# A change to a kernel

A Trainium2 kernel in raw Bass. Each change is traced through the code before it is run; then its result is given, and at the end why.

## The inputs

From the reference program:

~~~python
kernel_name = 'mk_adaln_ffn_d4_seqx_r8_746b77'
~~~

The reference program's inputs, by name, type and shape:

~~~text
x: float32 [64, 32, 512]
itok_B_8_3872: int32 [64]
itok_B_1_14: int32 [64]
itok_B_0_7: int32 [64]
itok_B_9_3973: int32 [64]
L0_cond_log_dt: float32 [32]
L0_cond_C: float32 [32, 64, 2]
L0_cond_log_A_real: float32 [32, 64]
L0_cond_A_imag: float32 [32, 64]
L0_cond_D: float32 [32]
L0_ffn_weight_fp8: float8_e4m3fn [512, 512]
L0_ffn_weight_scale: float32 [1]
L1_cond_weight: float32 [16, 512, 512]
L1_ffn_w1: float32 [1376, 512]
L1_ffn_w2: float32 [1376, 512]
L1_ffn_w3: float32 [512, 1376]
L2_cond_W: float32 [512, 512]
L2_cond_Wr: float32 [8, 512]
L2_cond_A: float32 [8, 16, 512]
L2_cond_B: float32 [8, 512, 16]
L2_ffn_Wq: float32 [64, 512]
L2_ffn_Wr: float32 [48, 64]
L2_ffn_aux_keys: float32 [128, 64]
L2_ffn_aux_values: float32 [128, 512]
L2_ffn_Wvd: float32 [32, 512]
L2_ffn_Wvu: float32 [512, 32]
L2_ffn_Wu1: float32 [128, 512]
L2_ffn_bu1: float32 [128]
L2_ffn_Wu2: float32 [1, 128]
L2_ffn_bu2: float32 [1]
L2_ffn_gate_w1: float32 []
L2_ffn_gate_bias: float32 []
L2_ffn_log_rel: float32 [128]
L3_cond_conv_w: float32 [1, 1, 5]
L3_ffn_W: float32 [512, 512]
L3_ffn_b: float32 [512]
L3_ffn_A: float32 [512, 32]
L3_ffn_Bmat: float32 [32, 512]
L3_ffn_LiMEs: float32 [8, 32]
~~~

## The kernel

This version passes the check below. Parts that the changes do not touch are left out, as marked.

~~~python
import numpy as np
import concourse.bass as bass
from concourse import mybir
from contextlib import ExitStack
f32 = mybir.dt.float32
f16 = mybir.dt.float16
bf16 = mybir.dt.bfloat16
i32 = mybir.dt.int32
u8 = mybir.dt.uint8
u16 = mybir.dt.uint16
ALU = mybir.AluOpType
ACT = mybir.ActivationFunctionType
AX = mybir.AxisListType
P = 128
NB, S, D = 64, 32, 512
TOK = NB * S
DC = D // P
TB = 4
TW = TOK // TB
NT = TW // P
TT = TOK // P
MODES = 64
LA, LC = 16, 32
PAD = P
KROW = PAD + D
GH = 2
HG = S // GH
ADAPT = 16
GB = 4
GX = 8
NGR = (NB + ADAPT * (GB - 1)) // GB
HID = 1376
HCH = [min(P, HID - P * c) for c in range((HID + P - 1) // P)]
NH = len(HCH)
E, R = 8, 16
BOT, RDIM, NSLOT, VB = 64, 48, 128, 32
RANK = 32
BLK = 64
HALF = 1408
SENT = 6
CMULT = LC + LA
ANCH = TOK // 2
# ... lines 43 to 46 left out
BOUNDS = ((NF4[:-1] + NF4[1:]) * np.float32(0.5)).astype(np.float32)
STEPS = (NF4[1:] - NF4[:-1]).astype(np.float32)
STEEP = 2.0 ** 40
ROUND = float(1.5 * 2 ** 23)
# ... lines 51 to 53 left out
TWO_PI = 2 * np.pi
PI_A = float(np.float32(6.28125))
PI_B = float(np.float32(np.round((TWO_PI - 6.28125) * 2 ** 21) / 2 ** 21))
PI_C = float(np.float32(TWO_PI - 6.28125 - PI_B))
C_ID = 0
C_MUL = C_ID + P
C_IOTA = C_MUL + CMULT
C_L = C_IOTA + P
C_PCOL = C_L + DC
C_BND = C_PCOL + 1
C_COLS = C_BND + len(BOUNDS)
def constants():
    c = np.zeros((P, C_COLS), np.float32)
    c[:, C_ID:C_ID + P] = np.eye(P)
    c[:, C_MUL:C_MUL + CMULT] = np.concatenate([np.arange(LC), LC * np.arange(LA)])
    c[:, C_IOTA:C_IOTA + P] = np.arange(P)
    p = np.arange(P)[:, None]
    c[:, C_L:C_L + DC] = np.arange(DC) * P + p
    c[:, C_PCOL] = np.arange(P)
    c[:, C_BND:] = -BOUNDS * np.float32(STEEP)
    diag = (np.arange(NB)[:, None] == (np.arange(TOK) // S)[None, :]).astype(np.float32)
    return c, diag
def build(nc, A, out):
    ctx = ExitStack()
    with ctx:
        def sb(name, shape, dt=f32):
            return ctx.enter_context(nc.sbuf_tensor(name, shape, dt))
        ps = ctx.enter_context(nc.psum_tensor("ps", [P, 8, 512], f32))
        kpad = nc.dram_tensor("kpad", [S, KROW], f32, kind="Internal")
        xkeep = nc.dram_tensor("xkeep", [P, DC, TOK], f32, kind="Internal")
        X = sb("X", [P, DC, TOK])
        Yp = sb("Yp", [P, DC * TOK + GB * S])
        Up = sb("Up", [P, DC, TOK + (GB - 1) * S])
        yf = Yp[:, 0:DC * TOK]
        Y = yf.rearrange("p (c n) -> p c n", c=DC)
        uf = Up[:, :, :].rearrange("p c n -> p (c n)")
        uc = uf[:, 0:DC * TOK].rearrange("p (c n) -> p c n", c=DC)
        T = sb("T", [P, 2, GH, D])
# ... lines 92 to 96 left out
        def chunk(wf, c):
            return wf[:, c * DC * P:c * DC * P + DC * HCH[c]].rearrange("p (k h) -> p k h", k=DC)
# ... lines 99 to 108 left out
        NTR = LC + 2 * LA
# ... lines 110 to 122 left out
        NS = len(strips)
# ... lines 124 to 143 left out
        NWS, WSINC = 3, [16, 32, 16]
        WS = [[w3f[:, o + c * D:o + (c + 1) * D] for c in range(k)] for o, k in ((DC * D, DC), (2 * DC * D, DC - 1), (0, DC))]
        WS[1].append(w1f[:, (NH - 3) * DC * P:(NH - 2) * DC * P])
        NG = 4
        gslot = ps[:, 0:NG, :].rearrange("p b (c n) -> p b c n", c=DC)
        l2w = w2f[:, 0:2048].rearrange("p (c o) -> p c o", c=DC)
        rawf = raw[:, :, :].rearrange("p a b -> p (a b)")
# ... lines 151 to 153 left out
        l2b = tail[:, 1024:1536]
        l2q = tail[:, 1536:1792].rearrange("p (c o) -> p c o", c=DC)
        wvd = tail[:, 1920:2048].rearrange("p (c o) -> p c o", c=DC)
        avT = acc[:, 0:512].rearrange("p (c o) -> p c o", c=DC)
        wvu = acc[0:VB, 512:1024]
        v1 = acc[0:VB, 1024:1024 + NSLOT]
        bm2 = rawf[0:2 * RANK, 2048:2560]
        l2r = sb("l2r", [P, DC, E])
        rq48 = sb("rq48", [BOT, RDIM])
        kk = sb("kk", [BOT + 1, 2 * NSLOT])
        akT = kk[:, NSLOT:]
        bu1 = sb("bu1", [P, 1])
        wu2 = sb("wu2", [P, 1])
        gsc = sb("gsc", [P, 3])
        lan_i = sb("lan_i", [P, TT], i32)
        lan = sb("lan", [P, TT])
        lbias = sb("lbias", [P, TT, E])
        b3 = sb("b3", [P, DC])
        b8 = sb("b8", [P, E])
        lim = sb("lim", [E, RANK])
        limT = sb("limT", [RANK, E])
        lim2 = sb("lim2", [E, 2 * RANK])
        cw = sb("cw", [P, 5])
        lc_i = sb("lc_i", [P, 1], i32)
        ilen = sb("ilen", [P, 2])
        sg = [yf[:, (DC * TOK // TW - 2 + i) * TW:(DC * TOK // TW - 1 + i) * TW] for i in range(2)]
        in_y = [yf[:, i * TW:(i + 1) * TW] for i in range(DC * TOK // TW - 2)]
        in_x = [X[:, i // TB, i % TB * TW:(i % TB + 1) * TW] for i in range(DC * TB)]
        in_t = [tf[:, i * TW:(i + 1) * TW] for i in range(4)]
        UPS = [(tb, c) for pair in range(0, TB, 2) for c in range(NH) for tb in (pair, pair + 1)]
        DOWNS = [(tb, c) for tb in range(TB) for c in range(NH)]
        in_u = [Up[:, i % DC, i // DC * TW:(i // DC + 1) * TW] for i in range(2 * DC)]
        RING = len(in_y) + len(in_x) + len(in_t) + len(in_u)
        T_FIRST = RING - len(in_t)
        slots, kept_x, after = {}, [], {}
# ... lines 189 to 205 left out
        X_FIRST = min(UPS.index(n) for n in kept_x)
        X_LAST = max(DOWNS.index(n) for n in kept_x)
        free = [0]
        def cut(n, parts=P):
            a = free[0]
            free[0] += n
            assert free[0] <= DC * TOK
            return uf[0:parts, a:a + n]
        def tiles(n, k, parts=P):
            return cut(n * k, parts).rearrange("p (t k) -> p t k", t=n)
# ... lines 216 to 230 left out
        PR = w1f[:, 0:TT * NSLOT].rearrange("p (t k) -> p t k", t=TT)
        PT = w1f[:, 2048:4096]
        SL, ZA, YM = 0, RANK, 2 * RANK
# ... lines 234 to 236 left out
        zt = w2f[0:YM, 0:TOK]
# ... lines 238 to 244 left out
        wT = w3f[0:E, 2048:3072]
        ysm = w3f[hi64, 3072:3072 + 4 * 40].rearrange("p (a b) -> p a b", a=4)
        l3w = w3f[:, 3584:5632].rearrange("p (c o) -> p c o", c=DC)
        yd = yf[hi64, 0:TOK]
        G = yf[:, TOK:2 * TOK]
        tmp = [yf[:, 2 * TOK + i * TW:2 * TOK + (i + 1) * TW] for i in range(2)]
        zp = [yf[0:YM, 2 * TOK + (2 + i) * TW:2 * TOK + (3 + i) * TW] for i in range(2)]
        results = [region[:, i * TW:(i + 1) * TW] for region, k in
                   ((w1f, 4), (tf, 4), (rawf, 4), (yf[:, 3 * TOK + 2 * TW:], 2), (vf, 2)) for i in range(k)]
        zg = yf[0:2 * E, 3 * TOK:3 * TOK + TOK // 2]
        var = sb("var", [P, TT, 2])
        lv = sb("lv", [P, TT])
        lvs = sb("lvs", [P, 2])
        lrn = sb("lrn", [P, TT])
        den = sb("den", [P, TT])
        gq = sb("gq", [P, 6, TT])
        s = {}
        for n in """g_xs d_nrm m_ready m_used g_nrm d_xs p_w16 a_rk a_v2 p_rke a_kk g_pad d_wz p_va a_va p_lgt a_lgt l_l3 a_w16 d_w16 d_ak d_rmx a_fo g_x2 l_cst l_s4 l_s5 l_w0 l_u l_x l_len l_ids l_kpa l_kpb l_keep l_back l_strip0 l_strip1 l_strip2 l_strip3 l_strip4 l_raw0 l_raw1 l_wa0 l_wa1 l_wa2 l_late l_prep l_l3w
                l_sml l_diag l_bm l_out d_sl
                v_step d_ones d_zp0 d_ang a_ang d_pp p_k d_k d_w0 p_conv d_conv p_ffn0 d_x1
                d_oneh p_ord d_ord p_ad ad_out  d_dq p_qt a_qt p_gu a_silu d_h p_down d_x2
                p_prep a_v1 p_v2 p_lg d_gl a_ge d_gate p_ha a_ha p_gx d_hg p_c2 a_c2 g_xc
                p_tr d_st p_q a_q p_gup a_gu p_lr a_lr p_sc d_am a_pr a_lv p_lv a_sg d_un a_gt
                d_pn p_pt a_pt p_aux d_x3 p_za a_zt d_yd d_ys a_yg d_gex p_gb a_g d_zg p_sl d_mx g_mx d_lg3 a_e3 d_th a_mk
                d_w3 p_wt a_wt p_pm d_zp p_o d_o""".split():
            s[n] = ctx.enter_context(nc.semaphore(n))
        block = ctx.enter_context(nc.Block())
        UNITS = [(1, c) for c in range(NH)] + [(3, q) for q in range(4)]
        NU = len(UNITS)
        LEV = len(BOUNDS)
        PARTS = LEV * NU
        NCV, NF0, NAD = 10, 28, 57
        UP_A = 17
        BANKS0 = [4, 5, 0, 1, 2, 3]
        BANKS_AUX = [6, 7, 4, 5]
        BANKS3 = [4, 5, 6, 7, 2, 3]
        QB = np.cumsum([0] + [2 if k == 1 else (NH + 3) // 4 for k, _ in UNITS]).tolist()
        K_CONV = [min(max(g - 4, 0), NCV) for g in range(HG)]
        K_FFN0 = [NCV + min(2 * (n + 1), NF0) for n in range(TB * DC)]
        AD_LAST = K_FFN0[-1] + NAD
        K_AD = [K_FFN0[-1] + (a + 1) * NAD // ADAPT for a in range(ADAPT)]
        W12 = LEV * NH
        K_UP = [AD_LAST - (-(W12 - AD_LAST) * (n + 1) // UP_A) if n < UP_A else
# ... lines 288 to 290 left out
        def normed(eng, u):
            if u == 0:
                eng.wait_ge(s["g_nrm"], 1)
            else:
                eng.wait_ge(s["d_nrm"], u)
        QBANK = [6 + i % 2 if i < QB[2] else 4 + i % 4 for i in range(QB[NU])]
        def free_bank(i):
            return max([j + 1 for j in range(i) if QBANK[j] == QBANK[i]], default=0)
        def parts_of(K, i, first=0):
            return range(K[i - 1] if i else first, K[i])
        def units_between(a, b):
            return [u for u in range(NU) if a < LEV * (u + 1) <= b]
        def turns_ffn0(n):
            return units_between(K_FFN0[n - 3] if n >= 3 else 0, K_FFN0[n - 2]) if n >= 2 else []
        def turns_ad(a):
            if a == 0:
                return []
            return units_between(K_AD[a - 2] if a >= 2 else K_FFN0[-1], K_AD[a - 1]) + (
                units_between(K_AD[a - 1], K_AD[a]) if a == ADAPT - 1 else [])
        def turns_up(n):
            late = [u for u in units_between(AD_LAST, PARTS)]
            at = {u: min(next(i for i in range(RING) if K_UP[i] >= LEV * (u + 1)) + (1 if u == NU - 2 else 2), RING - 1)
                  for u in late}
            return [u for u in late if at[u] == n]
        def unit_shape(u):
            return (HCH[UNITS[u][1]], 2 * D) if UNITS[u][0] == 1 else (P, HALF)
        def acc_of(u):
            return acc if u % 2 == 0 else tf if u >= 3 else acc_early
        def banks_before(u):
            return QB[u - 1] if u >= 2 else 0
# ... lines 321 to 341 left out
        def down_bank(tb):
            return 4 - 4 * (tb % 2)
        def tok(tb):
            return slice(tb * TW, (tb + 1) * TW)
        def tile(tb, t):
            return slice(tb * TW + t * P, tb * TW + (t + 1) * P)
        @block.sync
        def _(sp):
# ... lines 350 to 407 left out
            def keep(tb):
                sp.wait_ge(s["d_x1"], (tb + 1) * DC)
                sp.dma_start(xkeep.ap()[:, :, tok(tb)], X[:, :, tok(tb)]).then_inc(s["l_keep"], 16)
            def load_adapter(a):
                w = a % NWS
                if w == 1:
                    sp.dma_start(w3f[:, 2 * DC * D:2 * DC * D + (DC - 1) * D].rearrange("p (c o) -> p c o", c=DC - 1),
                                 A["wa"][a][0:(DC - 1) * P, :].rearrange("(c p) o -> p c o", p=P)).then_inc(s["l_wa1"], 16)
                    sp.dma_start(WS[1][DC - 1], A["wa"][a][(DC - 1) * P:, :]).then_inc(s["l_wa1"], 16)
                else:
                    o = DC * D if w == 0 else 0
                    sp.dma_start(w3f[:, o:o + DC * D].rearrange("p (c o) -> p c o", c=DC),
                                 A["wa"][a].rearrange("(c p) o -> p c o", p=P)).then_inc(s[f"l_wa{w}"], 16)
# ... lines 421 to 443 left out
            for u in units_between(K_AD[-4], PARTS):
                if u + 2 < NU:
                    load_unit(u + 2)
            sp.wait_ge(s["m_ready"], 15 * NU)
            for dst, name in ((l2a, "l2a"), (l2u, "wu1"), (l2q, "wq"), (wvd, "wvd")):
                sp.dma_start(dst, A[name].rearrange("(c p) o -> p c o", p=P)).then_inc(s["l_late"], 16)
            sp.dma_start(l2b, A["l2b"]).then_inc(s["l_late"], 16)
            sp.wait_ge(s["p_qt"], QB[NU])
            sp.wait_ge(s["p_gu"], TB * NH)
            sp.dma_start(l2w, A["l2w"].rearrange("(c p) o -> p c o", p=P)).then_inc(s["l_late"], 16)
            sp.dma_start(avT, A["avT"].rearrange("(c p) o -> p c o", p=P)).then_inc(s["l_prep"], 16)
            sp.dma_start(wvu, A["wvu"]).then_inc(s["l_prep"], 16)
            sp.wait_ge(s["p_down"], X_LAST + 1)
            sp.wait_ge(s["l_keep"], 16 * TB)
            for tb in range(TB):
                sp.dma_start(X[:, :, tok(tb)], xkeep.ap()[:, :, tok(tb)]).then_inc(s["l_back"], 16)
            sp.dma_start(aT, A["l3aT"]).then_inc(s["l_l3"], 16)
            sp.dma_start(wz[:, :, ZA:YM], A["l3a"].rearrange("(c p) o -> p c o", p=P)).then_inc(s["l_l3"], 16)
            sp.dma_start(diag, A["diag"]).then_inc(s["l_diag"], 16)
            sp.dma_start(bm2[RANK:, :], A["bmat"]).then_inc(s["l_bm"], 16)
            sp.wait_ge(s["p_down"], TB * NH)
            sp.dma_start(l3w, A["l3w"].rearrange("(c p) o -> p c o", p=P)).then_inc(s["l_l3w"], 16)
            for n in range(TB * DC):
                tb, oc = n // DC, n % DC
                sp.wait_ge(s["d_o"], n + 1)
                sp.dma_start(out[oc * P:(oc + 1) * P, tok(tb)], results[n]).then_inc(s["l_out"], 16)
            sp.wait_ge(s["l_out"], 16 * TB * DC)
        @block.gpsimd
        def _(pool):
            pool.dma_start(idc_i[:, :], A["ids"].rearrange("(n a) -> n a", a=1)).then_inc(s["l_ids"], 16)
            pool.dma_start(idr_i[:, :], A["ids"].partition_broadcast(NB)).then_inc(s["l_ids"], 16)
            for dst, src in ((l2r[:, :, :], A["wr"].rearrange("(c p) o -> p c o", p=P)), (rq48[:, :], A["wrq"]),
                             (akT[0:BOT, :], A["akT"]),
                             (akT[BOT:BOT + 1, :], A["log_rel"].partition_broadcast(1)),
                             (kk[BOT:BOT + 1, 0:NSLOT], A["log_rel"].partition_broadcast(1)),
                             (bu1[:, :], A["bu1"].rearrange("(n a) -> n a", a=1)), (wu2[:, :], A["wu2"]),
                             (gsc[:, 0:1], A["gate_w1"].partition_broadcast(P)),
                             (gsc[:, 1:2], A["gate_bias"].partition_broadcast(P)),
                             (gsc[:, 2:3], A["bu2"].partition_broadcast(P)),
                             (b3[:, :], A["b3"]), (b8[:, :], A["b3row"][0:E].partition_broadcast(P)),
                             (lim[:, :], A["lim"]), (limT[:, :], A["limT"]),
                             (cw[hi64, :], A["conv_w"].partition_broadcast(NB)),
                             (lc_i[hi64, :], A["len3"].rearrange("(n a) -> n a", a=1))):
                pool.dma_start(dst, src).then_inc(s["l_sml"], 16)
            for q in range(4):
                src = A["lang"][q]
                pool.dma_start(lan_i[q * S:(q + 1) * S, :], src.partition_broadcast(S)).then_inc(s["l_sml"], 16)
            h, w = unit_shape(0)
            pool.wait_ge(s["d_rmx"], 1)
            r = raw[0:h, 0, 0:w].rearrange("p (n k) -> p n k", k=BLK)
            nc.gpsimd.tensor_tensor(r, r, rmax[0:h, 0:w // BLK].unsqueeze(2).to_broadcast([h, w // BLK, BLK]),
                                    ALU.mult).then_inc(s["g_nrm"], 1)
            pool.wait_ge(s["d_ord"], 1)
            first = [pool.value_load(order[0:1, GX + i:GX + i + 1], min_val=0, max_val=NB - 1) for i in range(8)]
            pool.wait_ge(s["d_x1"], TB * DC)
            pool.sem_inc(s["g_xs"], GX - GB + 1)
            for i, b in enumerate(first):
                pool.tensor_copy(Y[:, :, (GX + i) * S:(GX + i + 1) * S], X[:, :, bass.ds(b * S, S)]).then_inc(s["g_xs"], 1)
            with pool.Fori(GX // 4 + 2, NB // 4) as t:
                bs = [pool.value_load(order[0:1, bass.ds(t * 4 + i, 1)], min_val=0, max_val=NB - 1) for i in range(4)]
                for i, b in enumerate(bs):
                    pool.tensor_copy(Y[:, :, bass.ds(t * (4 * S) + i * S, S)], X[:, :, bass.ds(b * S, S)]).then_inc(s["g_xs"], 1)
            nc.gpsimd.memset(Yp[:, DC * TOK:], 0.0).then_inc(s["g_xs"], GB)
            pool.wait_ge(s["l_back"], 16 * TB)
            for tb in range(TB - 2):
                pool.wait_ge(s["a_fo"], tb + 1)
                with pool.Fori(0, TW // S // 4) as t:
                    bs = [pool.value_load(order[0:1, bass.ds(t * 4 + (tb * (TW // S) + i), 1)], min_val=0, max_val=NB - 1)
                          for i in range(4)]
                    for i, b in enumerate(bs):
                        pool.tensor_tensor(X[:, :, bass.ds(b * S, S)], X[:, :, bass.ds(b * S, S)],
                                           fo[tb][:, :, bass.ds(t * (4 * S) + i * S, S)], ALU.add
                                           ).then_inc(s["g_x2"], 1)
            pool.wait_ge(s["p_down"], TB * NH)
            nc.gpsimd.memset(wz[:, :, 2 * E:ZA], 0.0).then_inc(s["g_pad"], 1)
            nc.gpsimd.memset(bm2[0:RANK, :], 0.0).then_inc(s["g_pad"], 1)
            nc.gpsimd.memset(w3f[0:YM, 0:TOK], 0.0).then_inc(s["g_pad"], 1)
            for tb in range(TB):
                pool.wait_ge(s["a_c2"], tb + 1)
                pool.wait_ge(s["p_c2"], tb + 1)
                nc.gpsimd.tensor_tensor(X[:, :, tok(tb)], X[:, :, tok(tb)], Y[:, :, tok(tb)], ALU.add
                                        ).then_inc(s["g_xc"], 1)
            pool.wait_ge(s["d_mx"], 1)
            nc.gpsimd.partition_all_reduce(gm2, mx2, P, bass.bass_isa.ReduceOp.absmax).then_inc(s["g_mx"], 1)
        NSML = 16 * 20
        @block.scalar
        def _(act):
# ... lines 531 to 538 left out
            def level(m):
                u, i = divmod(m, LEV)
                h, w = unit_shape(u)
                normed(act, u)
                if m >= 2:
                    act.wait_ge(s["m_used"], m - 1)
                nc.scalar.activation(above[0:h, m % 2, 0:w], raw[0:h, u % 2, 0:w], ACT.Relu,
                                     scale=STEEP, bias=cst[0:h, C_BND + i:C_BND + i + 1]).then_inc(s["m_ready"], 1)
            def evac_quant(u):
                for m, pairs in enumerate(quant_dests(u)):
                    act.wait_ge(s["p_qt"], QB[u] + m + 1)
                    for dst, src in pairs:
                        last = nc.scalar.activation(dst, src, ACT.Copy)
                    last.then_inc(s["a_qt"], 1)
# ... lines 553 to 573 left out
            def layer1_out(tb):
                act.wait_ge(s["p_down"], (tb + 1) * NH)
                b0 = down_bank(tb)
                nc.scalar.activation(fo[tb], ps[:, b0:b0 + 4, :], ACT.Copy).then_inc(s["a_fo"], 1)
# ... lines 578 to 606 left out
            def gates(tb):
                act.wait_ge(s["p_lgt"], tb + 1)
                if tb:
                    act.wait_ge(s["p_lg"], tb)
                nc.scalar.activation(lgT, ps[0:E, 1, :], ACT.Copy).then_inc(s["a_lgt"], 1)
                act.wait_ge(s["p_ha"], tb + 1)
                if tb:
                    act.wait_ge(s["d_hg"], tb)
                nc.scalar.activation(ha, ps[:, 0, :], ACT.Copy).then_inc(s["a_ha"], 1)
                act.wait_ge(s["d_gl"], tb + 1)
                nc.scalar.activation(ge, ge, ACT.Exp).then_inc(s["a_ge"], 1)
# ... lines 618 to 646 left out
            def turned(tb):
                act.wait_ge(s["p_pt"], tb + 1)
                nc.scalar.activation(PT[:, tok(tb)], ps[:, 4 + tb % 2, :], ACT.Copy).then_inc(s["a_pt"], 1)
            def slices(tb):
                act.wait_ge(s["p_za"], tb + 1)
                nc.scalar.activation(zt[:, tok(tb)], ps[0:YM, tb, :], ACT.Copy).then_inc(s["a_zt"], 1)
# ... lines 653 to 671 left out
        def _(pe):
            def mm(o, l, r, start, stop, **kw):
                return nc.tensor.matmul(o, l, r, start=start, stop=stop, **kw)
# ... lines 675 to 757 left out
            def up(n):
                tb, c = UPS[n]
                h = HCH[c]
                if tb == 0:
                    pe.wait_ge(s["a_qt"], QB[c + 1])
                if n >= 2:
                    pe.wait_ge(s["d_h"], n - 1)
                for wf, bk in ((w1f, n % 2), (w2f, 2 + n % 2)):
                    for k in range(DC):
                        last = mm(ps[0:h, bk, :], chunk(wf, c)[:, k, :], Up[:, k, tok(tb)], k == 0, k == DC - 1)
                last.then_inc(s["p_gu"], 1)
            def down(n):
                tb, c = DOWNS[n]
                h = HCH[c]
                pe.wait_ge(s["d_h"], UPS.index((tb, c)) + 1)
                if c == 0 and tb >= 2:
                    pe.wait_ge(s["a_fo"], tb - 1)
                if c == 0 and tb == 1:
                    pe.wait_ge(s["d_h"], TB * NH)
                for oc in range(DC):
                    last = mm(ps[:, down_bank(tb) + oc, :], W3T[0:h, c, oc * P:(oc + 1) * P], slots[tb, c][0:h, :], c == 0, c == NH - 1)
                last.then_inc(s["p_down"], 1)
            def prepare():
# ... lines 781 to 797 left out
                last.then_inc(s["p_v2"], 1)
                pe.wait_ge(s["a_rk"], 2)
                mm(ps[0:BOT, 4, 256:256 + NSLOT], wrn, rk, True, True).then_inc(s["p_rke"], 1)
            for n in range(RING):
                up(n)
# ... lines 803 to 812 left out
            pe.wait_ge(s["d_x2"], NB // 2)
            pe.wait_ge(s["g_x2"], NB // 2)
            pe.wait_ge(s["a_kk"], 1)
            pe.wait_ge(s["a_w16"], 1)
            pe.wait_ge(s["a_v2"], 2)
            def gates(tb):
                if tb >= 2:
                    pe.wait_ge(s["a_q"], tb - 1)
                for c in range(DC):
                    last = mm(ps[0:E, 1, :], l2r[:, c, :], X[:, c, tok(tb)], c == 0, c == DC - 1)
                last.then_inc(s["p_lgt"], 1)
                for c in range(DC):
                    last = mm(ps[:, 0, :], l2a[:, c, :], X[:, c, tok(tb)], c == 0, c == DC - 1)
                last.then_inc(s["p_ha"], 1)
                pe.wait_ge(s["a_lgt"], tb + 1)
                for t in range(NT):
                    last = nc.tensor.transpose(ps[:, 2, t * E:(t + 1) * E], lgT[:, t * P:(t + 1) * P], ident[0:E, 0:E])
                last.then_inc(s["p_lg"], 1)
            gates(0)
            for tb in range(TB):
# ... lines 833 to 838 left out
                        if oc == 2:
                            pe.wait_ge(s["d_am"], tb)
                    for c in range(DC):
                        mm(ps[:, 4 + oc, :], l2w[:, c, oc * P:(oc + 1) * P], X[:, c, tok(tb)], c == 0, False)
                if tb == 0:
                    pe.wait_ge(s["d_wz"], 2)
                    pe.wait_ge(s["g_pad"], 3)
                    for c in range(DC):
                        last = mm(ps[:, 3, 0:P], v2T[:, c, :], wz[:, c, :], c == 0, c == DC - 1)
                    last.then_inc(s["p_va"], 1)
                pe.wait_ge(s["d_gate"], tb + 1)
                if tb:
                    pe.wait_ge(s["d_st"], NT * tb)
# ... lines 852 to 870 left out
                for t in range(NT):
                    if tb or t >= 2:
                        pe.wait_ge(s["d_st"], NT * tb + t - 1)
                    else:
                        pe.wait_ge(s["a_va"], 1)
                    if t == 1 and tb + 1 < TB:
                        pe.wait_ge(s["d_gl"], tb + 2)
# ... lines 878 to 880 left out
                pe.wait_ge(s["a_q"], tb + 1)
                pe.wait_ge(s["d_ak"], 1)
                for t in range(NT):
                    last = mm(ps[:, 6 + t // 2, t % 2 * 2 * NSLOT:(t % 2 + 1) * 2 * NSLOT], qT[:, t * P:(t + 1) * P],
# ... lines 885 to 890 left out
            def slices(tb):
                if tb == 0:
                    pe.wait_ge(s["a_q"], TB)
                if tb == 2:
                    pe.wait_ge(s["d_st"], TT)
                pe.wait_ge(s["g_xc"], tb + 1)
                for c in range(DC):
                    mm(ps[:, tb, :], wz[:, c, :], X[:, c, tok(tb)], c == 0, False)
            def slices_aux(tb):
                pe.wait_ge(s["a_pt"], tb + 1)
                mm(ps[:, tb, :], va, PT[:, tok(tb)], False, True).then_inc(s["p_za"], 1)
            def turn_probs(tb):
                pe.wait_ge(s["d_pn"], tb + 1)
                if tb >= 2:
                    pe.wait_ge(s["a_pt"], tb - 1)
                for t in range(NT):
                    last = nc.tensor.transpose(ps[:, 4 + tb % 2, t * P:(t + 1) * P], PR[:, tb * NT + t, :], ident)
                last.then_inc(s["p_pt"], 1)
# ... lines 909 to 911 left out
            pe.wait_ge(s["a_lr"], TB)
            mm(ps[:, 5, 8:9], ones[:, :], lvs[:, 0:1], True, True).then_inc(s["p_lv"], 1)
            slices(2)
            slices(3)
# ... lines 916 to 920 left out
            for n in range(TB * DC):
                tb, oc = n // DC, n % DC
                if n >= 4:
                    pe.wait_ge(s["d_x3"], n - 3)
                mm(ps[:, BANKS_AUX[n % 4], :], v2[:, oc * P:(oc + 1) * P], PT[:, tok(tb)], True, True).then_inc(s["p_aux"], 1)
            pe.wait_ge(s["l_l3w"], 16)
            def base(n):
                tb, oc = n // DC, n % DC
                if n < 4:
                    pe.wait_ge(s["d_x3"], TB * DC - 4 + BANKS_AUX.index(BANKS3[n]) + 1)
                elif n < 6:
                    pe.wait_ge(s["a_zt"], n - 1)
                    pe.wait_ge(s["d_yd"], n - 1)
                else:
                    pe.wait_ge(s["d_o"], n - 5)
                for c in range(DC):
                    mm(ps[:, BANKS3[n % 6], :], l3w[:, c, oc * P:(oc + 1) * P], X[:, c, tok(tb)], c == 0, False)
            def spread_gate(tb):
                pe.wait_ge(s["d_gex"], tb + 1)
                if tb >= 2:
                    pe.wait_ge(s["a_g"], tb - 1)
                else:
                    pe.wait_ge(s["a_zt"], tb + 1)
                    pe.wait_ge(s["d_yd"], tb + 1)
                mm(ps[:, tb % 2, :], ones[:, :], gex[tb], True, True).then_inc(s["p_gb"], 1)
            def ranks(tb):
                if tb == 0:
                    pe.wait_ge(s["a_wt"], 2)
                if tb >= 2:
                    pe.wait_ge(s["d_zp"], tb - 1)
                mm(ps[0:YM, tb % 2, 0:256], lim2[:, :], wT[:, tb * 256:(tb + 1) * 256], True, True).then_inc(s["p_pm"], 1)
            def lift(n):
                tb, oc = n // DC, n % DC
                pe.wait_ge(s["d_zp"], tb + 1)
                mm(ps[:, BANKS3[n % 6], :], bm2[:, oc * P:(oc + 1) * P], zp[tb % 2], False, True).then_inc(s["p_o"], 1)
            for tb in range(TB):
                spread_gate(tb)
            base(0)
            base(1)
            base(2)
            pe.wait_ge(s["d_zg"], 1)
# ... lines 962 to 968 left out
            base(5)
            pe.wait_ge(s["d_w3"], 1)
            for k in range(2):
                for t in range(4):
                    last = nc.tensor.transpose(ps[0:E, k, t * P:(t + 1) * P], tm3[:, 4 * k + t, :], ident)
                last.then_inc(s["p_wt"], 1)
            ranks(0)
            ranks(1)
            pe.wait_ge(s["l_bm"], 16)
            for n in range(TB * DC):
                if n % DC == 0 and n and n // DC + 1 < TB:
                    ranks(n // DC + 1)
                lift(n)
                if n < 10 and n % 2:
                    base(6 + n // 2)
                elif n >= 10 and n + 1 < TB * DC:
                    base(n + 1)
        @block.vector
        def _(dve):
            V = nc.vector
            count = [0]
            def link(ins):
                count[0] += 1
                ins.then_inc(s["v_step"], 1)
                dve.wait_ge(s["v_step"], count[0])
            def tt(o, a, b, op):
                link(V.tensor_tensor(o, a, b, op))
            def ts(o, a, x, y, op0, op1):
                link(V.tensor_scalar(o, a, x, y, op0, op1))
            def stt(o, a, x, b, op0, op1):
                link(V.scalar_tensor_tensor(out=o, in0=a, scalar=x, in1=b, op0=op0, op1=op1))
            V.memset(ones[:, :], 1.0).then_inc(s["d_ones"], 1)
            V.memset(zpad, 0.0).then_inc(s["d_zp0"], 1)
            dve.wait_ge(s["l_s4"], 80)
            sl_ = [sm[:, i, :] for i in range(32)]
            ldt, lar, aim, cre, cim = sl_[0:5]
# ... lines 1005 to 1059 left out
            def cmul(xr, xi, ar, ai, br, bi):
                tt(t1, ar, br, ALU.mult)
                tt(t2, ai, bi, ALU.mult)
                tt(xr, t1, t2, ALU.subtract)
                tt(t1, ar, bi, ALU.mult)
                tt(t2, ai, br, ALU.mult)
                tt(xi, t1, t2, ALU.add)
# ... lines 1067 to 1141 left out
            def conv_out(g):
                dve.wait_ge(s["p_conv"], g + 1)
                V.tensor_tensor(Y.rearrange("p c (b s) -> p c s b", s=S)[:, :, g * GH:(g + 1) * GH, :],
                                ps[:, g % 6, :].rearrange("p (c k b) -> p c k b", c=DC, k=GH),
                                mnat[:, :, :].unsqueeze(2).to_broadcast([P, DC, GH, NB]), ALU.mult
                                ).then_inc(s["d_conv"], 1)
# ... lines 1148 to 1176 left out
            V.tensor_copy(order[:, NB:], gord[:, :]).then_inc(s["d_ord"], 1)
            dve.wait_ge(s["l_len"], 32)
            link(V.tensor_copy(lenf[:, :, :], leni[:, :, :]))
            for c in range(DC):
                link(V.tensor_scalar(mnat[:, c, :], lenf[:, 0, :], cst[:, C_L + c:C_L + c + 1], None, ALU.is_gt))
            for g in range(HG):
                for k in parts_of(K_CONV, g):
                    level(k)
                conv_out(g)
            dve.wait_ge(s["l_x"], 16)
            for n in range(TB * DC):
                tb, oc = n // DC, n % DC
# ... lines 1189 to 1193 left out
                V.scalar_tensor_tensor(out=X[:, oc, tok(tb)], in0=ps[:, BANKS0[n % len(BANKS0)], :], scalar=wsc[:, 0:1],
                                       in1=X[:, oc, tok(tb)], op0=ALU.mult, op1=ALU.add).then_inc(s["d_x1"], 1)
            dve.wait_ge(s["d_x1"], TB * DC)
            for i, b in enumerate(first):
                dve.tensor_copy(Y[:, :, i * S:(i + 1) * S], X[:, :, bass.ds(b * S, S)]).then_inc(s["d_xs"], 1)
            dve.wait_ge(s["d_conv"], HG)
            for c in range(DC):
# ... lines 1201 to 1205 left out
            link(V.tensor_copy(lan[:, :], lan_i[:, :]))
            tt(lbias[:, :, :], cst[:, C_IOTA:C_IOTA + E].unsqueeze(1).to_broadcast([P, TT, E]),
               lan[:, :].unsqueeze(2).to_broadcast([P, TT, E]), ALU.is_equal)
            ts(lbias[:, :, :], lbias[:, :, :], 5.0, None, ALU.mult, ALU.bypass)
            link(V.tensor_copy(ilen[hi64, 0:1], lc_i[hi64, :]))
            link(V.reciprocal(ilen[hi64, 1:2], ilen[hi64, 0:1]))
            link(V.memset(lim2[:, 0:RANK], 0.0))
            link(V.tensor_copy(lim2[:, RANK:], lim[:, :]))
            def hidden(n):
                h = HCH[UPS[n][1]]
                dve.wait_ge(s["a_silu"], n + 1)
                if n >= RING:
                    dve.wait_ge(s["p_down"], after[n] + 1)
                if n == T_FIRST:
                    dve.wait_ge(s["p_qt"], QB[NU - 1])
                if n == X_FIRST:
                    dve.wait_ge(s["l_keep"], 16 * TB)
                    dve.wait_ge(s["g_xs"], NB - GB + 1)
                V.tensor_tensor(slots[UPS[n]][0:h, :], sg[n % 2][0:h, :], ps[0:h, 2 + n % 2, :], ALU.mult
                                ).then_inc(s["d_h"], 1)
# ... lines 1226 to 1229 left out
            for n in range(RING, TB * NH):
                hidden(n)
            dve.wait_ge(s["l_back"], 16 * TB)
            n0 = (TB - 2) * (TW // S)
            dve.wait_ge(s["a_fo"], TB - 1)
            with dve.Fori(n0, n0 + TW // S, 4) as t:
                bs = [dve.value_load(order[0:1, bass.ds(t + i, 1)], min_val=0, max_val=NB - 1) for i in range(4)]
# ... lines 1237 to 1243 left out
            for i, b in enumerate(last):
                dve.tensor_tensor(X[:, :, bass.ds(b * S, S)], X[:, :, bass.ds(b * S, S)],
                                  ps[:, b0:b0 + 4, i * S:(i + 1) * S], ALU.add).then_inc(s["d_x2"], 1)
            dve.wait_ge(s["g_x2"], NB // 2)
            dve.wait_ge(s["d_x2"], NB // 2)
            for i in range(SENT):
# ... lines 1250 to 1252 left out
            dve.wait_ge(s["p_prep"], 1)
            V.tensor_scalar(akT[0:BOT, :], akT[0:BOT, :], float(BOT ** -0.5), None, ALU.mult).then_inc(s["d_ak"], 1)
            def gates(tb):
                dve.wait_ge(s["p_lg"], tb + 1)
# ... lines 1257 to 1275 left out
            V.tensor_copy(wz[:, :, YM:], mnat[:, :, :]).then_inc(s["d_wz"], 1)
            dve.wait_ge(s["l_l3w"], 16)
            V.tensor_copy(wz[:, :, 0:E], l3w[:, :, 0:E]).then_inc(s["d_wz"], 1)
# ... lines 1279 to 1328 left out
            def add_aux(tb):
                for oc in range(DC):
                    n = tb * DC + oc
                    dve.wait_ge(s["p_aux"], n + 1)
                    V.tensor_tensor(X[:, oc, tok(tb)], X[:, oc, tok(tb)], ps[:, BANKS_AUX[n % 4], :], ALU.add
                                    ).then_inc(s["d_x3"], 1)
# ... lines 1335 to 1345 left out
            V.scalar_tensor_tensor(out=ysm[:, 1, 0:S], in0=ysm[:, 0, 4:4 + S], scalar=cw[hi64, 4:5], in1=ysm[:, 1, 0:S],
                                   op0=ALU.mult, op1=ALU.add).then_inc(s["d_ys"], 1)
            add_aux(1)
            dve.wait_ge(s["a_yg"], 1)
            for tb in range(TB):
                V.tensor_tensor(gex[tb][hi64, :].rearrange("p (b s) -> p b s", s=S),
                                diag[:, tok(tb)].rearrange("p (b s) -> p b s", s=S),
                                ysm[:, 2:3, 0:S].to_broadcast([NB, TW // S, S]), ALU.mult).then_inc(s["d_gex"], 1)
            add_aux(2)
            add_aux(3)
            dve.wait_ge(s["a_zt"], TB)
            dve.wait_ge(s["a_g"], TB)
            V.tensor_tensor(zg, zt[0:2 * E, 1::2], G[0:2 * E, 1::2], ALU.mult).then_inc(s["d_zg"], 1)
            dve.wait_ge(s["p_sl"], 1)
            src = ps[:, 0, 0:8 * 2 * E].rearrange("p (t k) -> p t k", t=8)
# ... lines 1361 to 1378 left out
            for t in range(8):
                link(V.max(tp3[:, t, :], pr3[:, t, :]))
            V.tensor_tensor(mk3, pr3, tp3[:, :, 1:2].to_broadcast([P, 8, E]), ALU.subtract).then_inc(s["d_th"], 1)
            dve.wait_ge(s["a_mk"], 1)
            tt(tm3, pr3, mk3, ALU.mult)
            link(V.tensor_reduce(ss3[:, 3, :], tm3, AX.X, ALU.add))
            ts(ss3[:, 3, :], ss3[:, 3, :], 1e-9, None, ALU.add, ALU.bypass)
            link(V.reciprocal(ss3[:, 4, :], ss3[:, 3, :]))
            V.tensor_tensor(tm3, tm3, ss3[:, 4, :].unsqueeze(2).to_broadcast([P, 8, E]), ALU.mult).then_inc(s["d_w3"], 1)
            def ranks(tb):
                dve.wait_ge(s["p_pm"], tb + 1)
                if tb >= 2:
                    dve.wait_ge(s["p_o"], (tb - 1) * DC)
                V.scalar_tensor_tensor(out=zp[tb % 2].rearrange("p (a k) -> p a k", k=2),
                                       in0=ps[0:YM, tb % 2, 0:256].unsqueeze(2).to_broadcast([YM, 256, 2]), scalar=0.5,
                                       in1=zt[:, tok(tb)].rearrange("p (a k) -> p a k", k=2),
                                       op0=ALU.mult, op1=ALU.mult).then_inc(s["d_zp"], 1)
            ranks(0)
            ranks(1)
            for n in range(TB * DC):
                tb, oc = n // DC, n % DC
                if oc == 0 and tb and tb + 1 < TB:
                    ranks(tb + 1)
                dve.wait_ge(s["p_o"], n + 1)
                tt(tmp[n % 2], ps[:, BANKS3[n % 6], :], G[:, tok(tb)], ALU.mult)
                V.scalar_tensor_tensor(out=results[n], in0=tmp[n % 2], scalar=b3[:, oc:oc + 1],
                                       in1=X[:, oc, tok(tb)], op0=ALU.add, op1=ALU.add).then_inc(s["d_o"], 1)
def kernel(**inputs):
    import numpy as _np
    import concourse.bacc as _bacc
    from concourse import mybir as _mybir
    from concourse.bass_utils import run_bass_kernel_spmd as _run
    g = {k: _np.asarray(v) for k, v in inputs.items()}
    x = g["x"]
    const, diag = constants()
    lay = {
        "const": const, "diag": diag,
        "xconv": x.transpose(2, 1, 0).reshape(DC, P, S * NB)[:, ::-1],
        "xT": x.reshape(TOK, D).T,
        "log_A_real": g["L0_cond_log_A_real"].T, "A_imag": g["L0_cond_A_imag"].T,
        "C_re": g["L0_cond_C"][..., 0].T, "C_im": g["L0_cond_C"][..., 1].T,
        "log_dt": g["L0_cond_log_dt"], "Dskip": g["L0_cond_D"],
        "len0": g["itok_B_8_3872"], "len3": g["itok_B_9_3973"], "ids": g["itok_B_1_14"], "lang": g["itok_B_0_7"].reshape(TT, 4).T,
        "w0": g["L0_ffn_weight_fp8"].T, "w0scale": g["L0_ffn_weight_scale"],
        "wa": g["L1_cond_weight"].transpose(0, 2, 1),
        "w1": g["L1_ffn_w1"], "w2": g["L1_ffn_w2"], "w3": g["L1_ffn_w3"].reshape(D // 2, 2 * HID),
        "l2w": g["L2_cond_W"].T, "wr": g["L2_cond_Wr"].T, "l2a": g["L2_cond_A"].reshape(E * R, D).T,
        "l2b": g["L2_cond_B"].transpose(0, 2, 1).reshape(E * R, D),
        "wq": g["L2_ffn_Wq"].T, "wrq": g["L2_ffn_Wr"].T, "akT": g["L2_ffn_aux_keys"].T,
        "avT": g["L2_ffn_aux_values"].T, "wvd": g["L2_ffn_Wvd"].T, "wvu": g["L2_ffn_Wvu"].T,
        "wu1": g["L2_ffn_Wu1"].T, "bu1": g["L2_ffn_bu1"], "wu2": g["L2_ffn_Wu2"].T, "bu2": g["L2_ffn_bu2"],
        "gate_w1": g["L2_ffn_gate_w1"].reshape(1), "gate_bias": g["L2_ffn_gate_bias"].reshape(1),
        "log_rel": g["L2_ffn_log_rel"],
        "conv_w": g["L3_cond_conv_w"].reshape(5),
        "l3w": g["L3_ffn_W"].T, "b3": g["L3_ffn_b"].reshape(DC, P).T, "b3row": g["L3_ffn_b"],
        "l3a": g["L3_ffn_A"], "l3aT": g["L3_ffn_A"].T, "bmat": g["L3_ffn_Bmat"],
        "lim": g["L3_ffn_LiMEs"], "limT": g["L3_ffn_LiMEs"].T,
    }
    nc = _bacc.Bacc("TRN2", target_bir_lowering=False, num_devices=1)
    arrays, A = {}, {}
    for name, a in lay.items():
        a = _np.ascontiguousarray(a)
        arrays[f"in_{name}"] = a
        A[name] = nc.dram_tensor(f"in_{name}", a.shape, _mybir.dt.from_np(a.dtype), kind="ExternalInput").ap()
    out = nc.dram_tensor("out_T", (D, TOK), f32, kind="ExternalOutput").ap()
    build(nc, A, out)
    r = _run(nc, [arrays], core_ids=[0])
    return _np.ascontiguousarray(r.results[0]["out_T"].T).reshape(NB, S, D)
~~~

## The check

Each version is built for the chip and then run in the instruction-level simulator with its race detector on. The run must end, and the outputs must be finite and agree with the reference within bounds. A version can fail by a data race, a semaphore race, a deadlock, NaN or inf, wrong values, a read of memory that it has not written, or a refusal by the build. The simulator fills memory that was never written with NaN and refuses most reads of bytes that still belong to an earlier tile.

## Change 1, to the kernel above

~~~diff
--- before.py
+++ after.py
@@ -157,7 +157,7 @@
         avT = acc[:, 0:512].rearrange("p (c o) -> p c o", c=DC)
         wvu = acc[0:VB, 512:1024]
         v1 = acc[0:VB, 1024:1024 + NSLOT]
-        bm2 = rawf[0:2 * RANK, 2048:2560]
+        bm4 = rawf[:, 2048:2048 + P]
         l2r = sb("l2r", [P, DC, E])
         rq48 = sb("rq48", [BOT, RDIM])
         kk = sb("kk", [BOT + 1, 2 * NSLOT])
@@ -172,7 +172,7 @@
         b8 = sb("b8", [P, E])
         lim = sb("lim", [E, RANK])
         limT = sb("limT", [RANK, E])
-        lim2 = sb("lim2", [E, 2 * RANK])
+        lim4 = sb("lim4", [E, DC * RANK])
         cw = sb("cw", [P, 5])
         lc_i = sb("lc_i", [P, 1], i32)
         ilen = sb("ilen", [P, 2])
@@ -248,7 +248,7 @@
         yd = yf[hi64, 0:TOK]
         G = yf[:, TOK:2 * TOK]
         tmp = [yf[:, 2 * TOK + i * TW:2 * TOK + (i + 1) * TW] for i in range(2)]
-        zp = [yf[0:YM, 2 * TOK + (2 + i) * TW:2 * TOK + (3 + i) * TW] for i in range(2)]
+        zq = yf[:, 0:TOK]
         results = [region[:, i * TW:(i + 1) * TW] for region, k in
                    ((w1f, 4), (tf, 4), (rawf, 4), (yf[:, 3 * TOK + 2 * TW:], 2), (vf, 2)) for i in range(k)]
         zg = yf[0:2 * E, 3 * TOK:3 * TOK + TOK // 2]
@@ -259,7 +259,7 @@
         den = sb("den", [P, TT])
         gq = sb("gq", [P, 6, TT])
         s = {}
-        for n in """g_xs d_nrm m_ready m_used g_nrm d_xs p_w16 a_rk a_v2 p_rke a_kk g_pad d_wz p_va a_va p_lgt a_lgt l_l3 a_w16 d_w16 d_ak d_rmx a_fo g_x2 l_cst l_s4 l_s5 l_w0 l_u l_x l_len l_ids l_kpa l_kpb l_keep l_back l_strip0 l_strip1 l_strip2 l_strip3 l_strip4 l_raw0 l_raw1 l_wa0 l_wa1 l_wa2 l_late l_prep l_l3w
+        for n in """l_zq g_xs d_nrm m_ready m_used g_nrm d_xs p_w16 a_rk a_v2 p_rke a_kk g_pad d_wz p_va a_va p_lgt a_lgt l_l3 a_w16 d_w16 d_ak d_rmx a_fo g_x2 l_cst l_s4 l_s5 l_w0 l_u l_x l_len l_ids l_kpa l_kpb l_keep l_back l_strip0 l_strip1 l_strip2 l_strip3 l_strip4 l_raw0 l_raw1 l_wa0 l_wa1 l_wa2 l_late l_prep l_l3w
                 l_sml l_diag l_bm l_out d_sl
                 v_step d_ones d_zp0 d_ang a_ang d_pp p_k d_k d_w0 p_conv d_conv p_ffn0 d_x1
                 d_oneh p_ord d_ord p_ad ad_out  d_dq p_qt a_qt p_gu a_silu d_h p_down d_x2
@@ -277,7 +277,7 @@
         UP_A = 17
         BANKS0 = [4, 5, 0, 1, 2, 3]
         BANKS_AUX = [6, 7, 4, 5]
-        BANKS3 = [4, 5, 6, 7, 2, 3]
+        BANKS3 = [4, 5, 6, 7, 2, 3, 0, 1]
         QB = np.cumsum([0] + [2 if k == 1 else (NH + 3) // 4 for k, _ in UNITS]).tolist()
         K_CONV = [min(max(g - 4, 0), NCV) for g in range(HG)]
         K_FFN0 = [NCV + min(2 * (n + 1), NF0) for n in range(TB * DC)]
@@ -460,9 +460,14 @@
             sp.dma_start(aT, A["l3aT"]).then_inc(s["l_l3"], 16)
             sp.dma_start(wz[:, :, ZA:YM], A["l3a"].rearrange("(c p) o -> p c o", p=P)).then_inc(s["l_l3"], 16)
             sp.dma_start(diag, A["diag"]).then_inc(s["l_diag"], 16)
-            sp.dma_start(bm2[RANK:, :], A["bmat"]).then_inc(s["l_bm"], 16)
+            for oc in range(DC):
+                sp.dma_start(bm4[oc * RANK:(oc + 1) * RANK, :], A["bmat"][:, oc * P:(oc + 1) * P]).then_inc(s["l_bm"], 16)
             sp.wait_ge(s["p_down"], TB * NH)
             sp.dma_start(l3w, A["l3w"].rearrange("(c p) o -> p c o", p=P)).then_inc(s["l_l3w"], 16)
+            sp.wait_ge(s["a_zt"], TB)
+            sp.wait_ge(s["d_ys"], 1)
+            for oc in range(DC):
+                sp.dma_start(zq[oc * RANK:(oc + 1) * RANK, :], zt[ZA:YM, :]).then_inc(s["l_zq"], 16)
             for n in range(TB * DC):
                 tb, oc = n // DC, n % DC
                 sp.wait_ge(s["d_o"], n + 1)
@@ -516,7 +521,6 @@
                                            ).then_inc(s["g_x2"], 1)
             pool.wait_ge(s["p_down"], TB * NH)
             nc.gpsimd.memset(wz[:, :, 2 * E:ZA], 0.0).then_inc(s["g_pad"], 1)
-            nc.gpsimd.memset(bm2[0:RANK, :], 0.0).then_inc(s["g_pad"], 1)
             nc.gpsimd.memset(w3f[0:YM, 0:TOK], 0.0).then_inc(s["g_pad"], 1)
             for tb in range(TB):
                 pool.wait_ge(s["a_c2"], tb + 1)
@@ -842,7 +846,7 @@
                         mm(ps[:, 4 + oc, :], l2w[:, c, oc * P:(oc + 1) * P], X[:, c, tok(tb)], c == 0, False)
                 if tb == 0:
                     pe.wait_ge(s["d_wz"], 2)
-                    pe.wait_ge(s["g_pad"], 3)
+                    pe.wait_ge(s["g_pad"], 2)
                     for c in range(DC):
                         last = mm(ps[:, 3, 0:P], v2T[:, c, :], wz[:, c, :], c == 0, c == DC - 1)
                     last.then_inc(s["p_va"], 1)
@@ -931,10 +935,12 @@
                 elif n < 6:
                     pe.wait_ge(s["a_zt"], n - 1)
                     pe.wait_ge(s["d_yd"], n - 1)
+                elif n < 8:
+                    pe.wait_ge(s["d_zp"], TB)
                 else:
-                    pe.wait_ge(s["d_o"], n - 5)
+                    pe.wait_ge(s["d_o"], n - 7)
                 for c in range(DC):
-                    mm(ps[:, BANKS3[n % 6], :], l3w[:, c, oc * P:(oc + 1) * P], X[:, c, tok(tb)], c == 0, False)
+                    mm(ps[:, BANKS3[n % 8], :], l3w[:, c, oc * P:(oc + 1) * P], X[:, c, tok(tb)], c == 0, False)
             def spread_gate(tb):
                 pe.wait_ge(s["d_gex"], tb + 1)
                 if tb >= 2:
@@ -946,13 +952,13 @@
             def ranks(tb):
                 if tb == 0:
                     pe.wait_ge(s["a_wt"], 2)
-                if tb >= 2:
-                    pe.wait_ge(s["d_zp"], tb - 1)
-                mm(ps[0:YM, tb % 2, 0:256], lim2[:, :], wT[:, tb * 256:(tb + 1) * 256], True, True).then_inc(s["p_pm"], 1)
+                mm(ps[:, tb // 2, tb % 2 * 256:tb % 2 * 256 + 256], lim4[:, :], wT[:, tb * 256:(tb + 1) * 256], True, True
+                   ).then_inc(s["p_pm"], 1)
             def lift(n):
                 tb, oc = n // DC, n % DC
                 pe.wait_ge(s["d_zp"], tb + 1)
-                mm(ps[:, BANKS3[n % 6], :], bm2[:, oc * P:(oc + 1) * P], zp[tb % 2], False, True).then_inc(s["p_o"], 1)
+                g = slice(oc * RANK, (oc + 1) * RANK)
+                mm(ps[:, BANKS3[n % 8], :], bm4[g, :], zq[g, tok(tb)], False, True).then_inc(s["p_o"], 1)
             for tb in range(TB):
                 spread_gate(tb)
             base(0)
@@ -972,17 +978,16 @@
                 for t in range(4):
                     last = nc.tensor.transpose(ps[0:E, k, t * P:(t + 1) * P], tm3[:, 4 * k + t, :], ident)
                 last.then_inc(s["p_wt"], 1)
-            ranks(0)
-            ranks(1)
-            pe.wait_ge(s["l_bm"], 16)
-            for n in range(TB * DC):
-                if n % DC == 0 and n and n // DC + 1 < TB:
-                    ranks(n // DC + 1)
-                lift(n)
-                if n < 10 and n % 2:
-                    base(6 + n // 2)
-                elif n >= 10 and n + 1 < TB * DC:
-                    base(n + 1)
+            for tb in range(TB):
+                ranks(tb)
+            pe.wait_ge(s["l_bm"], 16 * DC)
+            last_base = 5
+            for group in ([0, 1, 2, 3], [4, 5, 6, 7], [8, 9, 10, 11], [12, 13], [14], [15]):
+                while last_base < group[-1]:
+                    last_base += 1
+                    base(last_base)
+                for n in group:
+                    lift(n)
         @block.vector
         def _(dve):
             V = nc.vector
@@ -1209,8 +1214,7 @@
             ts(lbias[:, :, :], lbias[:, :, :], 5.0, None, ALU.mult, ALU.bypass)
             link(V.tensor_copy(ilen[hi64, 0:1], lc_i[hi64, :]))
             link(V.reciprocal(ilen[hi64, 1:2], ilen[hi64, 0:1]))
-            link(V.memset(lim2[:, 0:RANK], 0.0))
-            link(V.tensor_copy(lim2[:, RANK:], lim[:, :]))
+            link(V.tensor_copy(lim4[:, :].rearrange("p (a r) -> p a r", a=DC), lim[:, :].unsqueeze(1).to_broadcast([E, DC, RANK])))
             def hidden(n):
                 h = HCH[UPS[n][1]]
                 dve.wait_ge(s["a_silu"], n + 1)
@@ -1385,22 +1389,16 @@
             ts(ss3[:, 3, :], ss3[:, 3, :], 1e-9, None, ALU.add, ALU.bypass)
             link(V.reciprocal(ss3[:, 4, :], ss3[:, 3, :]))
             V.tensor_tensor(tm3, tm3, ss3[:, 4, :].unsqueeze(2).to_broadcast([P, 8, E]), ALU.mult).then_inc(s["d_w3"], 1)
-            def ranks(tb):
-                dve.wait_ge(s["p_pm"], tb + 1)
-                if tb >= 2:
-                    dve.wait_ge(s["p_o"], (tb - 1) * DC)
-                V.scalar_tensor_tensor(out=zp[tb % 2].rearrange("p (a k) -> p a k", k=2),
-                                       in0=ps[0:YM, tb % 2, 0:256].unsqueeze(2).to_broadcast([YM, 256, 2]), scalar=0.5,
-                                       in1=zt[:, tok(tb)].rearrange("p (a k) -> p a k", k=2),
-                                       op0=ALU.mult, op1=ALU.mult).then_inc(s["d_zp"], 1)
-            ranks(0)
-            ranks(1)
+            dve.wait_ge(s["l_zq"], 16 * DC)
+            for tb in range(TB):
+                dve.wait_ge(s["p_pm"], tb // 2 * 2 + 2)
+                zv = zq[:, tok(tb)].rearrange("p (a k) -> p a k", k=2)
+                V.scalar_tensor_tensor(out=zv, in0=ps[:, tb // 2, tb % 2 * 256:tb % 2 * 256 + 256].unsqueeze(2).to_broadcast(
+                    [P, 256, 2]), scalar=0.5, in1=zv, op0=ALU.mult, op1=ALU.mult).then_inc(s["d_zp"], 1)
             for n in range(TB * DC):
                 tb, oc = n // DC, n % DC
-                if oc == 0 and tb and tb + 1 < TB:
-                    ranks(tb + 1)
                 dve.wait_ge(s["p_o"], n + 1)
-                tt(tmp[n % 2], ps[:, BANKS3[n % 6], :], G[:, tok(tb)], ALU.mult)
+                tt(tmp[n % 2], ps[:, BANKS3[n % 8], :], G[:, tok(tb)], ALU.mult)
                 V.scalar_tensor_tensor(out=results[n], in0=tmp[n % 2], scalar=b3[:, oc:oc + 1],
                                        in1=X[:, oc, tok(tb)], op0=ALU.add, op1=ALU.add).then_inc(s["d_o"], 1)
 def kernel(**inputs):
~~~

### Trace

1. Hunks in order.
 - `bm2` becomes `bm4 = rawf[:, 2048:2176]`.
 - `lim2` [8, 64] becomes `lim4` [8, 128].
 - `zp` becomes `zq = yf[:, 0:2048]`.
 - Semaphore `l_zq` is added.
 - `BANKS3` gains banks 0 and 1.
 - SP: four `bm4` loads on `l_bm`, then four SBUF copies `zt[32:64]` to `zq` on `l_zq`.
 - Pool: the `bm2` memset goes, and PE's `g_pad` wait drops to 2.
 - PE: `base`, `ranks` and `lift` move to eight banks, packed ranks and K=32 lifts; the final loop is regrouped.
 - DVE: the `lim4` fill, a merged scale loop, and evacuation `% 8`.

2. `bm4` bytes. Can the loads overwrite live data? `rawf` results take four times 512 columns, 0 to 2047, so they end where `bm4` starts. The loads sit after SP's waits on `m_ready` 15*NU, `p_qt` QB[NU] and `p_gu` TB*NH, which finish the dequantisation that reads `raw`. Each load is `bmat[:, oc*128:(oc+1)*128]`, shape [32, 128], into partitions 32*oc to 32*oc+31. Four increments of 16 give 64, and PE waits `16 * DC` = 64, reachable only when all four are complete. All 128 rows are written before any lift.

3. `lim4`. The view [8, 4, 32] receives `lim` [8, 32] broadcast over the group axis, so columns 32g+r hold `lim[:, r]`. It is a linked DVE write at the place of the old fill, and PE first reads it after `d_w3`. SBUF growth is 256 bytes per partition. The old zero half needs no counterpart, since only real rank rows are now contracted.

4. `zq` source. `zt` is `w2f[0:64, 0:2048]`; rows 32 to 63 come from `wz[:, :, ZA:YM]`, the `l3a` columns. SP waits `a_zt` TB; ACT increments it once per `zt` tile, so at 4 all are written. Later users of `zt` in the printed code, such as `zg`, only read it. The copies write [32, 2048] to partitions 0, 32, 64 and 96.

5. `zq` destination. Is another holder of `yf[:, 0:2048]` still alive? It is Y's chunk c=0, read by pool's `X + Y`; `slices(tb)` waits `g_xc` tb+1, and `a_zt` 4 follows all four. On partitions 64 to 127 it is `yd`; SP also waits `d_ys`, whose instruction reads `ysm`, downstream of `yd`. The instructions that read `yd` are in omitted lines 1335 to 1345; the printed `d_ys` instruction needs their result. `G` starts at 2048, `tmp` at 4096 and `zg` at 6144, so none overlaps. Removing `zp` leaves columns 5120 to 6143 free.

6. Does SP's new wait close a cycle with the output DMAs behind it? `a_zt` needs slices and `g_xc`; `d_ys` precedes `d_gex` on DVE. `l3w`, needed by `d_wz` and `base`, is issued before the new waits. Neither wait depends on `d_o` or on an output DMA, so there is no cycle.

7. `g_pad`. Pool now increments twice (`wz`, `w3f`) and PE waits 2, covering both memsets. The removed memset's only purpose was `bm2` rows 0 to 31, which no longer exist. `wz[:, :, 2*E:ZA]` is still zeroed.

8. Ranks. tb 0 and 1 write bank 0 columns 0 to 255 and 256 to 511; tb 2 and 3 do the same in bank 1. Each has start True. The second start in a bank clears bits but not data, as the Trainium skill's PSUM page states, and nothing accumulates afterwards. Can DVE read bank 0 while PE writes it? DVE waits `tb // 2 * 2 + 2`: 2, 2, 4, 4, so both writes of the bank are complete. Prior tenants: the `p_wt` transposes are read before `a_wt` 2; `p_sl` and the gate banks are read before `d_w3`, since DVE passed `p_sl` and `a_g` TB earlier.

9. Scaling. DVE waits `l_zq` 64, then writes `zv` from PSUM times 0.5 times the same `zv`; the in-place patterns are identical, and there is one PSUM tensor input. Row 32g+r becomes 0.5 * pm[r] * z[r], as before, replicated per group. `d_zp` ends at 4.

10. Final loop by hand. `last_base` 5.
 - Group 0: lifts 0 to 3 wait `d_zp` 1 and hit banks 4, 5, 6, 7.
 - Group 1: bases 6 and 7 wait `d_zp` 4, so DVE has left banks 0 and 1; lifts 4 to 7 hit banks 2, 3, 0, 1.
 - Group 2: bases 8 to 11 wait `d_o` 1 to 4, exactly the previous tenants n=0 to 3; `p_o` already reaches 8.
 - Bases 12 and 13 need `d_o` 5 and 6; base 14 needs 7; base 15 needs 8, tenants 4 to 7. All were lifted earlier.
 - DVE's read of n waits `p_o` n+1, after the lift.
 No PE wait needs a later PE instruction, so no deadlock.

11. Accumulation. `base` starts with start True over the whole bank and leaves the sum open; the lift adds with False, True. Between base(n) and lift(n) no other group starts in that bank: base 6 and 7 own banks 0 and 1 alone, and every reuse is eight apart.

12. Row tiles. Do two row tiles meet in one bank? In each group the four lifts use partitions 0, 32, 64, 96 and four different banks. The full-height base before a lift in the same bank occupies the lift's row group too, and the TensorE page gives matmuls in-order start and completion. Lift 14 after base 14 in bank 0 is such a case.

13. Operand legality. `bm4[g, :]` and `zq[g, ...]` start on equal partitions, K=32, M=128, N=512. The TensorE page lists starts 0, 32, 64 and 96 as valid. Whether this builder derives the position for 96 without an argument is not visible; the Trainium skill does not say it refuses.

14. Forecast: the version is expected to pass. The riskiest new access is the `zq` copy over `yd` and Y, closed by `sp.wait_ge(s["d_ys"], 1)` with `a_zt` TB. Remaining doubt lies in the start partition 96 and in omitted users of these regions.

Verdict before the run: it passes the check (chance of passing: 70 in 100).

### Result

The version passed the check. It also gave the right result on a Trainium2 chip.

## Why change 1 passed

A near version failed with a data race:

~~~text
PsumBankConflict: PSUM bank conflict (core 0): DVE READ(ps) and the earlier PE WRITE(ps) both use PSUM bank 0, partitions 0-31, and nothing orders them: the earlier instruction is PE instruction #1630 and engine DVE is only synchronized with PE instructions through #1628.
Prior Instruction I-6282 :  PE Matmult out=[dt.float32@ps_set+256:[[4096, 128], [1, 256]]] in=[dt.float32@W3T_set+2560:[[5632, 8], [1, 256]], dt.float32@lim4_set:[[128, 8], [1, 128]]] start_tensor_calc=True stop_tensor_calc=True tile_size=(32, 128) tile_position=(0, 0)  update:S[p_pm]++1
[cut]
~~~

From that version to this one:

~~~diff
--- before.py
+++ after.py
@@ -953,5 +953,5 @@
                 if tb == 0:
                     pe.wait_ge(s["a_wt"], 2)
-                mm(ps[:, tb % 2, tb // 2 * 256:tb // 2 * 256 + 256], lim4[:, :], wT[:, tb * 256:(tb + 1) * 256], True, True
+                mm(ps[:, tb // 2, tb % 2 * 256:tb % 2 * 256 + 256], lim4[:, :], wT[:, tb * 256:(tb + 1) * 256], True, True
                    ).then_inc(s["p_pm"], 1)
             def lift(n):
@@ -1392,7 +1392,7 @@
             dve.wait_ge(s["l_zq"], 16 * DC)
             for tb in range(TB):
-                dve.wait_ge(s["p_pm"], tb + 1)
+                dve.wait_ge(s["p_pm"], tb // 2 * 2 + 2)
                 zv = zq[:, tok(tb)].rearrange("p (a k) -> p a k", k=2)
-                V.scalar_tensor_tensor(out=zv, in0=ps[:, tb % 2, tb // 2 * 256:tb // 2 * 256 + 256].unsqueeze(2).to_broadcast(
+                V.scalar_tensor_tensor(out=zv, in0=ps[:, tb // 2, tb % 2 * 256:tb % 2 * 256 + 256].unsqueeze(2).to_broadcast(
                     [P, 256, 2]), scalar=0.5, in1=zv, op0=ALU.mult, op1=ALU.mult).then_inc(s["d_zp"], 1)
             for n in range(TB * DC):
~~~

The easiest place to break is the packing of four `ranks` results into two banks while DVE reads them. The PSUM page gives the rule: a TensorE write and a VectorE access to one bank × quadrant must be ordered, even at different columns.

Here `ps[:, tb // 2, tb % 2 * 256:...]` puts tb 0 and 1 in bank 0, and tb 2 and 3 in bank 1. DVE waits `p_pm` for `tb // 2 * 2 + 2`, that is 2, 2, 4, 4, so both writes of a bank are complete before its first read. While DVE reads bank 0, PE can write only bank 1 of these two banks; lifts 0 to 3, which wait `d_zp` 1, go to banks 4 to 7. The next writers of banks 0 and 1, bases 6 and 7, wait `d_zp` at TB = 4.

The near version used bank `tb % 2`, columns `tb // 2 * 256`, and waited `tb + 1`. Tb 0 and tb 2 then share bank 0, and DVE's first read waits only for `p_pm` 1. The named write goes to `ps_set+256` from `W3T_set+2560`, which is 2048 + 2 * 256: `ranks(2)`, PE #1630. DVE was synchronised only through #1628, which by that count is `ranks(0)`. The DVE instruction is not printed, but its first scaling read is the likely one. Disjoint columns did not help.

The trace in hindsight. The forecast was right. Step 8 decided it: it asked whether DVE can read bank 0 while PE writes it, and closed that with the waits 2, 2, 4, 4.

Step 12 is false in "In each group the four lifts": only the first three groups have four lifts; the others have two, one and one. That the lifts of one group use different banks stands, since lifts 12 and 13 go to banks 2 and 3.

Step 5 rested on left-out lines for the readers of `yd`, and on a guess that the `d_ys` instruction needs their result; the pass found no race there in the simulator. Step 13's doubt about start partition 96 is settled: the build accepted it, and the chip gave the right result.

To carry over. When several matmul results are packed into one PSUM bank, check that the reader's wait covers every write to that bank × quadrant that does not itself wait for the reader, not only the columns it reads.
